# A change to a kernel

A Trainium2 kernel in raw Bass. Each change is traced through the code before it is run; then its result is given, and at the end why.

## The inputs

From the reference program:

~~~python
kernel_name = 'mk_adaln_d1_jaxref_r8_71baa8'
_drawn_inputs = setup_inputs
def setup_inputs(seed: int=0):
    np.random.seed(seed)
    _w = jnp.asarray
    def _L0_attn_setup():
        import jax, jax.numpy as jnp
        import numpy as np
        HIDDEN = 256
        KEY = 256
        EPS = 1e-05
        key = jax.random.key(seed)
        k1, k2, k3 = jax.random.split(key, 3)
        B, S = (4, 256)
        x = jax.random.normal(k1, (B, S, HIDDEN), dtype=jnp.float32)
        bq = 1.0 / np.sqrt(HIDDEN)
        qkv = jax.random.uniform(k2, (HIDDEN, KEY * 3), minval=-bq, maxval=bq, dtype=jnp.float32)
        bo = 1.0 / np.sqrt(KEY)
        o_proj = jax.random.uniform(k3, (KEY, HIDDEN), minval=-bo, maxval=bo, dtype=jnp.float32)
        gamma = jnp.ones((HIDDEN,), dtype=jnp.float32)
        beta = jnp.zeros((HIDDEN,), dtype=jnp.float32)
        return {'x': x, 'qkv': qkv, 'o_proj': o_proj, 'gamma': gamma, 'beta': beta}
    _L0_attn_in = _L0_attn_setup()
    def _L0_ffn_setup():
        import jax, jax.numpy as jnp
        import numpy as np
        TOP_K = 4
        key = jax.random.key(seed)
        ks = jax.random.split(key, 8)
        B, S, D, E, H, HS = (2, 256, 256, 16, 128, 512)
        scaled = lambda k, shape, fan: jax.random.normal(k, shape, jnp.float32) * fan ** (-0.5)
        return {'x': jax.random.normal(ks[0], (B, S, D), jnp.float32), 'w_router': scaled(ks[1], (D, E), D), 'we1': scaled(ks[2], (E, D, H), D), 'we3': scaled(ks[3], (E, D, H), D), 'we2': scaled(ks[4], (E, H, D), H), 'ws1': scaled(ks[5], (D, HS), D), 'ws3': scaled(ks[6], (D, HS), D), 'ws2': scaled(ks[7], (HS, D), HS)}
    _L0_ffn_in = _L0_ffn_setup()
    _L0_c = _w((lambda *s: np.random.randn(*s).astype(np.float32) * 0.05)(2, 256))
    _L0_wmod = _w((lambda *s: np.random.randn(*s).astype(np.float32) * 0.05)(256, 6 * 256) * 256 ** (-0.5))
    _d = {'L0_attn_x': _L0_attn_in['x'], 'L0_attn_qkv': _L0_attn_in['qkv'], 'L0_attn_o_proj': _L0_attn_in['o_proj'], 'L0_attn_gamma': _L0_attn_in['gamma'], 'L0_attn_beta': _L0_attn_in['beta'], 'L0_ffn_w_router': _L0_ffn_in['w_router'], 'L0_ffn_we1': _L0_ffn_in['we1'], 'L0_ffn_we3': _L0_ffn_in['we3'], 'L0_ffn_we2': _L0_ffn_in['we2'], 'L0_ffn_ws1': _L0_ffn_in['ws1'], 'L0_ffn_ws3': _L0_ffn_in['ws3'], 'L0_ffn_ws2': _L0_ffn_in['ws2'], 'L0_c': _L0_c, 'L0_wmod': _L0_wmod}
    _x0 = _d['L0_attn_x']
    _d['L0_attn_x'] = jax.random.normal(jax.random.fold_in(jax.random.key(seed), 1), (2, 1024, 256), dtype=_x0.dtype)
    del _x0
    return _d
def setup_inputs(seed=0):
    import zlib
    import numpy as np
    out = dict(_drawn_inputs(seed))
    spreads = {'L0_attn_gamma': (1.0, 0.6), 'L0_attn_beta': (0.0, 0.8)}
    factors = {'L0_attn_qkv': 5.127,
     'L0_attn_o_proj': 5.288,
     'L0_ffn_w_router': 3.585,
     'L0_ffn_we1': 3.366,
     'L0_ffn_we3': 3.273,
     'L0_ffn_we2': 3.227,
     'L0_ffn_ws1': 7.321,
     'L0_ffn_ws3': 6.899,
     'L0_ffn_ws2': 6.845}
    for name, (base, spread) in spreads.items():
        noise = np.random.default_rng([zlib.crc32(name.encode()), seed]).standard_normal(out[name].shape)
        drawn = base * np.exp(spread * noise) if base else spread * noise
        out[name] = jnp.asarray(drawn.astype(out[name].dtype))
    for name, factor in factors.items():
        out[name] = (out[name] * factor).astype(out[name].dtype)
    return out
~~~

## The kernel

This version passes the check below. Parts that the changes do not touch are left out, as marked.

~~~python
from contextlib import ExitStack
import concourse.bass as bass
from concourse import mybir
F32 = mybir.dt.float32
F32R = mybir.dt.float32r
I32 = mybir.dt.int32
U32 = mybir.dt.uint32
ALU = mybir.AluOpType
ACT = mybir.ActivationFunctionType
AX = mybir.AxisListType
PE_ENGINE, SP_ENGINE, DVE_ENGINE = mybir.EngineType.PE, mybir.EngineType.SP, mybir.EngineType.DVE
P = 128
D = 256
DC = D // P
B, S = 2, 1024
T = B * S
NT = S // P
TILES = B * NT
# ... lines 19 to 22 left out
SH = HS // H
EX = SH + E
TB = 512
NB = T // TB
BT = TB // P
# ... lines 28 to 39 left out
ORDER = (0, 1, 2, 3, 4, 5, 8, 6, 9, 7, 10, 11, 12, 13, 14, 15)
AT = tuple(ORDER.index(tile) for tile in range(TILES))
# ... lines 42 to 52 left out
NPAIR = NTL // 2
UNITS_SH = NB * SH
RING = 4
Y_ROWS = T * (TOPK + 1) + 2 * RING * P
LOADS = ((7, 12), (0, 4), (4, 7), (12, 16))
LOAD_OF = {e: n for n, (first, end) in enumerate(LOADS) for e in range(first, end)}
def tiles_of(n):
    return range(1 if n == NPAIR - 1 else 2)
def loads_of(n):
    return sum(len(tiles_of(m)) for m in range(n % RING, n + 1, RING))
def products(n):
    return sum(1 + len(tiles_of(m)) for m in range(n + 1))
OWN = 6
RINGED = NPAIR - OWN
def own_loads():
    return sum(len(tiles_of(n)) for n in range(RINGED, NPAIR))
OWN_BEHIND = {5 + 3 * m: RINGED + m for m in range(OWN)}
# ... lines 70 to 75 stand in the diff
def end_of_place(k, b):
    if k < TOPK - 1 or GROUP_OF[b] == NG - 1:
        return k
    return TOPK + GROUP_OF[b]
ADDED_AHEAD = {NPAIR - 3: NB - 1, NPAIR - 2: 0, NPAIR - 1: 1}
def slot_of(tile):
    if tile < NT:
        return tile
    return tile if tile < NT + BT else tile - NT - BT
UNITS_OF = [index // BT + 1 for index in (index_of(t) for t in range(TILES))]
UNITS = sum(UNITS_OF)
def units_of(t):
    first, i = sum(UNITS_OF[:t]), index_of(t)
# ... lines 89 to 92 left out
def token_runs():
    runs = []
    for t, tile in enumerate(ORDER):
# ... lines 96 to 114 left out
for _group in (g for s in range(FIRST, LAST + 2) for g in norms_of(s)):
    _count = len(set(POWERS.values())) + 1
# ... lines 117 to 120 left out
UNITS_FIRST = 12
QUERY_FIRST = {1: 3, 2: 3, 3: 1}
def adaln_block(nc, x, qkv, o_proj, gamma, beta, w_router, we1, we3, we2, ws1, ws3, ws2, c_in, wmod, out):
# ... lines 124 to 126 left out
    with ctx:
# ... lines 128 to 133 left out
        def at(name, where, shape, dt=F32):
            return nc.alloc_sbuf_tensor_at(name, list(shape), dt, offset=ORIGIN + 4 * where)
# ... lines 136 to 159 left out
        rows_c = at("rows_c", SCR + 512, [B * DC, P])
        rows_gb = at("rows_gb", SCR + 640, [2 * DC, P])
        mask_raw = at("mask_raw", SCR + 1280, [P, P])
        RP = A + 12800
        rpool = at("rpool", RP, [P, Bq + 17408 - RP], F32R)
        w_hi_r = at("w_hi_routed", Bq + 3072, [P, E, WX], F32R)
        act_g = at("act_g", Bq + 15360, [P, 2, TB])
        act_t = at("act_t", Bq + 15360, [P, TAIL, TB])
        act_kept = at("act_kept", C + 2048, [P, TB])
        gated = at("gated", Bq + 16384, [P, BT, D])
        def unit(n):
            if n < UNITS_FIRST:
                return 2 * (n % 2), act_g[:, n % 2, :]
# ... lines 173 to 179 stand in the diff
            return max(n - TAIL, UNITS_FIRST - 1)
        h2T_hi = at("h2T_hi", C, [P, NB, DC, TB], F32R)
        h2T_lo = at("h2T_lo", C + 4096, [P, NB, DC, TB], F32R)
        xT_hi = at("xT_hi", C, [P, 2, 2, DC, P], F32R)
        gT_hi = at("gT_hi", C + 1024, [P, 2, 2, P], F32R)
        r_silu = at("r_silu", C + 1536, [P, 2, 2, H])
        xT_lo = at("xT_lo", C + 4096, [P, 2, 2, DC, P], F32R)
        gT_lo = at("gT_lo", C + 5120, [P, 2, 2, P], F32R)
        r_g = at("r_g", C + 5632, [P, 2, 2, H])
        x1 = at("x1", X1, [P, TILES, D])
        hrow = at("hrow", HR, [P, TILES, ROW])
        hrow_i = hrow[:].bitcast(I32)
        empty = at("empty", HR + (TILES - 1) * ROW, [P, ROW])
        xs = at("xs", HR, [P, RING, 2, ROW])
        xs_own = [at(f"xs_own{n}", where, [P, ROW]) for n, where in enumerate(
# ... lines 195 to 198 left out
        y_in = [at(f"y_in{k}", where, [P, TILES, D]) for k, where in enumerate(
# ... lines 200 to 202 left out
        ident = sb("ident", [P, P])
# ... lines 204 to 211 left out
        earlier = sb("earlier", [P, P])
# ... lines 213 to 255 left out
        def r_part(at_, n):
            return rpool[:, at_:at_ + n]
# ... lines 258 to 272 left out
        def vq(v0, q0, t):
            at = v_at(v0, ORDER[t])
            apart = q0 + t % 2 * D - at
            return r_part(at, 2 * apart).rearrange("p (two x) -> p two x", two=2)[:, :, 0:D]
# ... lines 277 to 283 left out
        ps = ctx.enter_context(nc.psum_tensor("ps", [P, 8, BANK], F32))
# ... lines 285 to 292 left out
        def pv_side(t, at_, n):
            bank = Y1 if t == TILES - 1 else 2 * (t % 2) + 1
            return ps[:, bank, at_:at_ + n]
# ... lines 296 to 300 left out
        s_out = sem("out_stored")
# ... lines 302 to 312 left out
        tl = {n: sem("t_" + n) for n in (
            "bn1", "stat1", "u", "h", "bn2", "stat2", "xlo", "negmax", "vqlo", "ptlo", "rinv", "x1", "bn3", "stat3",
# ... lines 315 to 333 left out
        s_ab, s_y, s_silu, s_g, s_gated, s_shared = (sem(n) for n in (
# ... lines 335 to 338 left out
        s_rxT, s_rxhi, s_rxlo, s_rgu, s_rsilu, s_rg, s_rgT, s_rghi, s_rglo, s_rdown, s_ry = (sem("r_" + n) for n in (
            "xT", "xhi", "xlo", "gate_up", "silu", "g", "gT", "ghi", "glo", "down", "y"))
        s_yin = [[sem(f"y_in{k}_{b}") for b in range(NB)] for k in (1, 2, 3)]
        s_mark_const, s_marks = sem("mark_const"), sem("marks")
        s_sum, s_scaled, s_done = sem("sums"), sem("rows_scaled"), sem("tiles_done")
        x_t = x.rearrange("b (i p) d -> b i p d", p=P)
        out_t = out.rearrange("b (i p) d -> (b i) p d", p=P)
        def load_routed(eng, first, end, sem_):
            for c in range(DC):
                rows = slice(c * P, (c + 1) * P)
                for w, to in ((we1, w1_at(c)), (we3, w3_at(c))):
                    eng.dma_start(w_raw_r[:, first:end, to:to + H],
# ... lines 351 to 365 left out
        def whole(b):
            return [m[:, b * BT:(b + 1) * BT, :] for m in y_in]
        block = ctx.enter_context(nc.Block())
        @block.sync
        def _(sp):
# ... lines 371 to 398 left out
            for c in range(DC):
                rows = slice(c * P, (c + 1) * P)
# ... lines 401 to 413 left out
            for n, (first, end) in enumerate(LOADS):
# ... lines 415 to 431 left out
            def load_rows(n, of, loaded):
                for i in tiles_of(n):
                    row = sp.snap(of[i], min_val=0, max_val=XG_ROWS - P)
                    sp.dma_start(rows_of(n)[i], xg[bass.ds(row, P), :]).then_inc(loaded, 16)
            for n in range(RINGED):
# ... lines 437 to 445 left out
                if n in OWN_BEHIND:
                    m = OWN_BEHIND[n]
                    sp.load(own_place, places[0:1, 2 * m:2 * m + 2])
                    if m == RINGED:
                        sp.wait_ge(s_y, UNITS_FIRST)
                        sp.wait_ge(s_shared, UNITS_FIRST // SH)
                    load_rows(m, own_place, s_own)
            for k in range(TOPK):
                for b in (3, 0, 1, 2) if k < TOPK - 1 else range(NB):
                    if b == 3 or k == TOPK - 1:
                        for r in range(RING):
                            sp.wait_ge(s_back[r], counts[end_of_place(k, b), r])
                    first = (1 + k) * T + b * TB
                    sp.dma_start(whole(b)[k], yb[first:first + TB, :].rearrange("(p t) d -> p t d", t=BT)
                                 ).then_inc(s_yin[max(k, 1) - 1][b], 16)
            for b in range(NB - 1):
# ... lines 462 to 474 stand in the diff
            nc.gpsimd.memset(ident[:], 1.0).then_inc(s_const, 1)
            nc.gpsimd.memset(mask_raw[:], 0.0).then_inc(s_const, 1)
            nc.gpsimd.memset(minus_half[:], -0.5).then_inc(s_const, 1)
            pool.wait_ge(s_const, 3)
            pool.wait_ge(s_eps, 1)
            nc.gpsimd.affine_select(out=ident[:], in_=ident[:], compare_op=ALU.is_equal, fill=0.0, base=0,
                                    pattern=[[-1, P]], channel_multiplier=1).then_inc(s_const, 1)
            nc.gpsimd.affine_select(out=mask_raw[:], in_=mask_raw[:], compare_op=ALU.is_ge, fill=MASKED,
                                    base=0, pattern=[[-1, P]], channel_multiplier=1).then_inc(s_const, 1)
            nc.gpsimd.memset(empty[:], 0.0).then_inc(s_empty, 1)
            def router_constants():
                nc.gpsimd.memset(ones[:], 1.0).then_inc(s_ones2, 1)
                nc.gpsimd.memset(earlier[:], 1.0).then_inc(s_ones2, 1)
# ... lines 488 to 506 left out
            def inverse_std(group):
                (n, t), count = group[0], POWERS[group[0]]
                norms, j = slice(n - 1, group[-1][0]), place_of(n, t)
# ... lines 510 to 513 left out
                nc.gpsimd.tensor_tensor(v, mv[:, norms, j, 1], eps[:].broadcast_to(wide), ALU.add).then_inc(s_veps, 1)
# ... lines 515 to 518 left out
            def mean_shift(n, t):
                j = place_of(n, t)
                inverted(pool, n, t)
                nc.gpsimd.tensor_scalar(shift[:, n - 1, t % 4:t % 4 + 1], mv[:, n - 1, j, 0:1],
                                        rstd[:, n - 1, j:j + 1], -1.0, ALU.mult, ALU.mult
                                        ).then_inc(tl[f"shift{n}"], 1)
            def residual(t):
# ... lines 526 to 528 left out
                mine = x1[:, ORDER[t], :]
                nc.gpsimd.tensor_tensor(mine, h[:, t % 2, :], mod_a[:, row_of(t), 2 * D:3 * D], ALU.mult
                                        ).then_inc(tl["rmul"], 1)
                done(pool, "rmul", t)
                nc.gpsimd.tensor_tensor(mine, mine, x_in[:, t % 4, :], ALU.add
# ... lines 534 to 547 left out
            for s in range(FIRST, LAST + 2):
                if -3 < s < 0:
                    residual(s + 3)
                for m, group in enumerate(norms_of(s)):
# ... lines 552 to 581 left out
        def _(act):
# ... lines 583 to 602 left out
            nc.scalar.activation(ident_r[:], ident[:], ACT.Copy).then_inc(s_constr, 1)
# ... lines 604 to 638 left out
            def silu_step(n):
# ... lines 640 to 643 left out
                elif n != UNITS_FIRST:
                    act.wait_ge(s_y, before_unit(n) + 1)
                if n == UNITS_FIRST + 1:
                    act.wait_ge(s_shared, UNITS_FIRST // SH)
# ... lines 648 to 651 left out
            def norm2(t):
# ... lines 653 to 656 left out
                nc.scalar.activation(hrow[:, t, 0:D], x1[:, ORDER[t], :], ACT.Identity, scale=rstd[:, 2, j:j + 1],
# ... lines 658 to 682 left out
            for s in range(FIRST, LAST + 1):
# ... lines 684 to 735 left out
                if 0 <= t < TILES:
# ... lines 737 to 746 left out
                    else:
                        nc.scalar.activation(vq(V_HI, Q_HI, t), ps[:, Y1, :].rearrange("p (two x) -> p two x", two=2),
# ... lines 749 to 758 left out
                if s - 1 in RANKED_AT and s < LAST:
                    router_exp(RANKED_AT.index(s - 1))
# ... lines 761 to 772 left out
            for n in range(2, UNITS_FIRST):
# ... lines 774 to 804 left out
            silu_step(UNITS_FIRST)
# ... lines 806 to 817 left out
            for n in range(UNITS_FIRST + 1, UNITS_SH):
                silu_step(n)
        @block.vector
        def _(dve):
# ... lines 822 to 825 left out
            def modulation1(b):
                dve.wait_ge(s_mod1_mm, b + 1)
                nc.vector.tensor_copy(mod_a[:, b, 0:D], ps[:, b, 0:D]).then_inc(s_mod1, 1)
                nc.vector.tensor_scalar(mod_a[:, b, D:2 * D], ps[:, b, D:2 * D], 1.0, None, ALU.add
                                        ).then_inc(s_mod1, 1)
            gates = [0]
            def gate(dst, src, tmp):
# ... lines 833 to 835 left out
                then(nc.vector.tensor_scalar(tmp, src, 0.0, 2.0, ALU.is_ge, ALU.mult))
                if src is not dst:
                    then(nc.vector.tensor_scalar(dst, src, -1.0, GATE_FLOOR, ALU.mult, ALU.max))
# ... lines 839 to 841 left out
                else:
                    dve.wait_ge(s_gt, gates[0])
                    then(nc.vector.scalar_tensor_tensor(out=dst, in0=dst, scalar=-1.0, in1=dst, op0=ALU.mult,
# ... lines 845 to 848 left out
                return nc.vector.scalar_tensor_tensor(out=dst, in0=tmp, scalar=-1.0, in1=dst, op0=ALU.add,
                                                      op1=ALU.mult)
# ... lines 851 to 859 left out
            def wvo_gate(b):
                dve.wait_ge(s_wvo_raw, 1)
                dve.wait_ge(s_ga, b + 1)
                for c in range(DC):
                    last = nc.vector.tensor_tensor(wT_sb[:, b, c, :], wT_sb[:, 2, c, :], mod_a[:, b, 2 * D:3 * D],
                                                   ALU.mult)
# ... lines 866 to 870 left out
            def modulation2():
                dve.wait_ge(s_cols_mm, 1)
                for half in range(2):
                    for c in range(DC):
                        src = ps[:, 4, (half * DC + c) * B:(half * DC + c + 1) * B]
                        last = nc.vector.tensor_scalar(mod_cols[:, :, half, c], src, float(half), None, ALU.add)
# ... lines 877 to 894 left out
            def vq_lo(t):
# ... lines 896 to 904 left out
                nc.vector.tensor_tensor(vq(V_LO, Q_LO, t), ps[:, Y1, :].rearrange("p (two x) -> p two x", two=2),
                                        vq(V_HI, Q_HI, t).bitcast(F32), ALU.subtract).then_inc(tl["vqlo"], 1)
            def norm2_lo(t):
                b, j = divmod(ORDER[t], BT)
                done(dve, "hhi", t)
                tok = slice(j * P, (j + 1) * P)
# ... lines 911 to 929 left out
            def route_choose(g):
                mine = lg[:, g % 2]
# ... lines 932 to 934 left out
                for t in range(BT):
                    link(nc.vector.max(top8[:, t, :], mine[:, t, :]))
                settle()
                nc.vector.tensor_tensor(cw[:], mine, top8[:, :, 0:1].broadcast_to(full), ALU.subtract
                                        ).then_inc(s_shifted, 1)
                fourth = top8[:, :, TOPK - 1:TOPK].broadcast_to(full)
                link(nc.vector.tensor_tensor(above[:], mine, fourth, ALU.is_gt))
                link(nc.vector.tensor_tensor(chosen[:], mine, fourth, ALU.is_equal))
                settle()
                link(nc.vector.tensor_reduce(need[:], above[:], AX.X, ALU.add))
                link(nc.vector.tensor_tensor_scan(flat(nth), flat(reset_e), flat(chosen), 0.0, ALU.mult, ALU.add))
                settle()
                link(nc.vector.tensor_scalar(need[:], need[:], -1.0, float(TOPK), ALU.mult, ALU.add))
# ... lines 948 to 950 left out
                link(nc.vector.tensor_tensor(chosen[:], chosen[:], nth[:], ALU.mult))
                settle()
                nc.vector.tensor_tensor(chosen[:], chosen[:], above[:], ALU.add).then_inc(s_chosen, 1)
            def route_count(g):
                dve.wait_ge(s_chosen, g + 1)
                link(nc.vector.tensor_tensor_scan(flat(nth), flat(reset_e), flat(chosen), 0.0, ALU.mult, ALU.add))
                link(nc.vector.tensor_reduce(in_group[:], chosen[:].rearrange("p t e -> p e t"), AX.X, ALU.add))
                settle()
                link(nc.vector.tensor_tensor(picked[:], nth[:], chosen[:], ALU.mult))
                nc.vector.tensor_tensor(carry[:, g + 1, :], carry[:, g, :], in_group[:, :, 0], ALU.add
                                        ).then_inc(s_carry, 1)
                dve.wait_ge(s_carry, g + 1)
            def rank_read(g):
# ... lines 964 to 967 left out
                nc.vector.tensor_tensor(above[:], src.rearrange("p (t e) -> p t e", e=E),
                                        region[:].rearrange("p (t e) -> p t e", t=1).broadcast_to(full), ALU.add
                                        ).then_inc(s_rank_read, 1)
            def route_slots(g):
                tiles = slice(g * BT, (g + 1) * BT)
                def end_of(m, i):
                    return m[:, tiles, D:ROW].rearrange("p t (e two) -> p t e two", two=2)[:, :, :, i]
                link(nc.vector.scalar_tensor_tensor(
                    out=end_of(hrow_i, 0), in0=nth[:], scalar=float(T),
                    in1=tok_at[:, tiles].rearrange("p (t e) -> p t e", e=1).broadcast_to(full),
                    op0=ALU.mult, op1=ALU.add))
                dve.wait_ge(s_rexp, g + 1)
                link(nc.vector.tensor_tensor(cw[:], cw[:], chosen[:], ALU.mult))
                settle()
                link(nc.vector.tensor_reduce(total[:], cw[:], AX.X, ALU.add))
                dve.wait_ge(s_rank_read, g + 1)
                for k in range(TOPK):
                    link(nc.vector.scalar_tensor_tensor(out=matched[:, k, :], in0=flat(picked), scalar=float(k + 1),
                                                        in1=flat(above), op0=ALU.is_equal, op1=ALU.mult))
# ... lines 987 to 989 left out
                link(nc.vector.scalar_tensor_tensor(out=end_of(hrow, 1), in0=cw[:], scalar=TOPK / (TOPK + 1.0),
                                                    in1=total[:].broadcast_to(full), op0=ALU.mult, op1=ALU.mult))
                settle()
                with nc.allow_low_precision(reason="whole numbers, one of each sum is not nought"):
                    nc.vector.tensor_reduce(slot_u[:, tiles, :].rearrange("p t k -> p k t"),
                                            matched[:].rearrange("p k (t e) -> p k t e", e=E), AX.X, ALU.add
                                            ).then_inc(s_slots, 1)
            def route_places():
# ... lines 998 to 1006 left out
                link(nc.vector.tensor_reduce(tiles_of.rearrange("p (e m) -> p e m", m=1), over[:], AX.X, ALU.add))
# ... lines 1008 to 1010 left out
                link(nc.vector.tensor_tensor_scan(upto, ones[:, 0:E], tiles_of, 0.0, ALU.mult, ALU.add))
# ... lines 1012 to 1017 left out
                link(nc.vector.tensor_reduce(tv[:, 0:1], past, AX.X, ALU.add))
                settle()
                link(nc.vector.tensor_tensor(a1, own, from_, ALU.mult))
                link(nc.vector.tensor_tensor(a2, own, count, ALU.mult))
                settle()
                link(nc.vector.tensor_reduce(tv[:, 1:2], a1, AX.X, ALU.add))
                link(nc.vector.tensor_reduce(tv[:, 2:3], a2, AX.X, ALU.add))
                settle()
                link(nc.vector.tensor_scalar(tv[:, 3:4], lane[:], tv[:, 1:2], float(P), ALU.subtract, ALU.mult))
# ... lines 1027 to 1030 left out
                link(nc.vector.tensor_scalar(tv[:, 7:8], tv[:, 6:7], 2.0, float(D), ALU.mult, ALU.add))
# ... lines 1032 to 1034 left out
                link(nc.vector.scalar_tensor_tensor(out=tv[:, 5:6], in0=tv[:, 0:1], scalar=float(CAP), in1=tv[:, 4:5],
                                                    op0=ALU.mult, op1=ALU.add))
                nc.vector.tensor_tensor(tv[:, 8:9], tv[:, 3:4], tv[:, 4:5], ALU.subtract).then_inc(s_tv, 1)
            def route_marks():
# ... lines 1039 to 1045 left out
                link(nc.vector.tensor_reduce(last_tile[:, TOPK:ENDS, :], begun_of, AX.X, ALU.add))
                settle()
                link(nc.vector.tensor_scalar(last_tile[:, TOPK:ENDS, 0], last_tile[:, TOPK:ENDS, 0],
                                             tb[:, 3, E - 1:E], None, ALU.add))
                settle()
                dve.wait_ge(s_mark_const, 1 + RING)
                for first, end in ((0, TOPK), (TOPK, ENDS)):
# ... lines 1053 to 1058 left out
                    link(nc.vector.tensor_reduce(passed[:, first:end, :],
                                                 begun.rearrange("p (k r n) -> p k r n", k=n, r=RING), AX.X, ALU.add))
                    settle()
                nc.vector.scalar_tensor_tensor(out=marks[:], in0=passed[:], scalar=32.0,
                                               in1=sent_all[:].broadcast_to((P, ENDS, RING)),
                                               op0=ALU.mult, op1=ALU.min).then_inc(s_marks, 1)
            def route_tables():
# ... lines 1066 to 1075 left out
                link(nc.vector.tensor_tensor(aside[:, 0, :], aside[:, 0, :], spare[:], ALU.mult))
# ... lines 1077 to 1085 left out
            def g_step(n):
                bank, whole = unit(n)
                dve.wait_ge(s_silu, n + 1)
                nc.vector.scalar_tensor_tensor(out=whole, in0=whole, scalar=1.0 / (TOPK + 1), in1=ps[:, bank + 1, :],
                                               op0=ALU.mult, op1=ALU.mult).then_inc(s_g, 1)
            def shared_out(b):
                dve.wait_ge(s_y, SH * (b + 1))
# ... lines 1093 to 1097 left out
                for i in range(2):
                    nc.vector.tensor_tensor(gated[:, i * BT // 2:(i + 1) * BT // 2, :],
                                            ps[:, 4 + i, :].rearrange("p (t d) -> p t d", d=D), gate_, ALU.mult
                                            ).then_inc(s_gated, 1)
                dve.wait_ge(s_gated, 2 * (b + 1))
                mine = x1[:, b * BT:(b + 1) * BT, :]
                done(dve, "z2", max(AT[b * BT:(b + 1) * BT]))
                nc.vector.tensor_tensor(mine, mine, gated[:], ALU.add).then_inc(s_shared, 1)
            sums = [0]
            def then(ins):
                sums[0] += 1
                ins.then_inc(s_sum, 1)
            def summed():
                dve.wait_ge(s_sum, sums[0])
            def add_place(b, k):
                y = whole(b)
                dve.wait_ge(s_yin[k - 1][b], 32 if k == 1 else 16)
                if k > 1:
                    summed()
                then(nc.vector.tensor_tensor(y[0], y[0], y[k], ALU.add))
            def gate_of(b, n):
                return gate_b[:, b * TB // S:b * TB // S + 1, :].broadcast_to((P, n, D))
            def scale(b):
                y = whole(b)[0]
                summed()
                nc.vector.tensor_tensor(y, y, gate_of(b, BT), ALU.mult).then_inc(s_scaled, 1)
            def finish(b):
                mine = x1[:, b * BT:(b + 1) * BT, :]
# ... lines 1126 to 1141 stand in the diff
                nc.vector.tensor_tensor(x1[:, ORDER[t], :], h[:, t % 2, :], mod_a[:, row_of(t), 2 * D:3 * D], ALU.mult
                                        ).then_inc(tl["rmul"], 1)
            def residual_added(t):
                done(dve, "rmul", t)
                nc.vector.tensor_tensor(x1[:, ORDER[t], :], x1[:, ORDER[t], :], x_in[:, t % 4, :], ALU.add
                                        ).then_inc(tl["resid"], 1)
            def stats1(a):
                dve.wait_ge(s_x[a % 4], (a // 4 + 1) * 16)
                stats(1, x_in[:, a % 4, :], a)
            def norm1_centred(c):
                done(dve, "stat1", c)
                done(dve, "resid", c - 2)
                done(dve, "xn", c - 2)
                if index_of(c) == 0:
                    dve.wait_ge(s_mod1, 2 * (row_of(c) + 1))
                nc.vector.scalar_tensor_tensor(out=h[:, c % 2, :], in0=x_in[:, c % 4, :],
                                               scalar=mv[:, 0, c % 4, 0:1], in1=mod_a[:, row_of(c), D:2 * D],
                                               op0=ALU.subtract, op1=ALU.mult).then_inc(tl["u"], 1)
            def norm1_scaled(c):
                inverted(dve, 1, c)
                done(dve, "u", c)
                nc.vector.scalar_tensor_tensor(out=h[:, c % 2, :], in0=h[:, c % 2, :],
                                               scalar=rstd[:, 0, c % 4:c % 4 + 1], in1=mod_a[:, row_of(c), 0:D],
                                               op0=ALU.mult, op1=ALU.add).then_inc(tl["h"], 1)
# ... lines 1166 to 1203 left out
            for s in range(0, LAST + 1):
# ... lines 1205 to 1231 left out
                if 0 <= t < TILES:
                    done(dve, "exp", t)
                    done(dve, "x1", t - 4)
# ... lines 1235 to 1241 left out
                if 0 <= t < TILES:
                    if t in RANKED_AT:
                        rank_read(RANKED_AT.index(t))
# ... lines 1245 to 1249 left out
                    nc.vector.scalar_tensor_tensor(out=x1[:, ORDER[t], :], in0=pv_out(t),
                                                   scalar=rinv[:, t % 4:t % 4 + 1], in1=x1[:, ORDER[t], :],
                                                   op0=ALU.mult, op1=ALU.add).then_inc(tl["x1"], 1)
# ... lines 1253 to 1256 left out
                if 0 <= t < TILES:
                    done(dve, "x1", t)
                    stats(3, x1[:, ORDER[t], :], t)
# ... lines 1260 to 1275 left out
                if s in RANKED_AT:
                    route_choose(RANKED_AT.index(s))
                if s in RANKED_AT:
                    route_count(RANKED_AT.index(s))
                if s - 1 in RANKED_AT:
                    route_slots(RANKED_AT.index(s - 1))
# ... lines 1282 to 1297 left out
            for n in range(SH, UNITS_FIRST):
# ... lines 1299 to 1333 left out
            def g_rows(n):
                dve.wait_ge(s_rsilu, n + 1)
                dve.wait_ge(s_kept, kept(n))
                of = slice(2 * n, 2 * n + len(tiles_of(n)))
                nc.vector.tensor_tensor(dest[:, of], ends[:, n, 0:len(tiles_of(n)), 0].bitcast(I32),
                                        aside[:, 0, of], ALU.max).then_inc(s_rg, 1)
                for i in tiles_of(n):
                    nc.vector.scalar_tensor_tensor(out=r_g[:, n % 2, i, :], in0=r_silu[:, n % 2, i, :],
                                                   scalar=ends[:, n, i, 1:2],
                                                   in1=ps[:, n % 2, i * D + H:(i + 1) * D], op0=ALU.mult,
                                                   op1=ALU.mult).then_inc(s_rg, 1)
            g_step(UNITS_FIRST)
            x_lo_rows(0)
            shared_out(UNITS_FIRST // SH - 1)
            for n in range(NPAIR + 1):
                if n in ADDED_AHEAD:
                    add_place(ADDED_AHEAD[n], 1)
                if n < NPAIR:
                    g_rows(n)
                if n == 0:
                    x_lo_rows(1)
                if n + 2 < NPAIR:
# ... lines 1356 to 1365 stand in the diff
            finish(0)
            add_place(1, 3)
            g_step(UNITS_FIRST + 2)
            scale(1)
            finish(1)
            add_place(2, 3)
# ... lines 1372 to 1381 stand in the diff
                nc.tensor.matmul(dst, w[0], x_[0], start=first, stop=False)
                nc.tensor.matmul(dst, w[0], x_[1], start=False, stop=False)
                return nc.tensor.matmul(dst, w[1], x_[0], start=False, stop=last)
            def modulation(dst, n0, n1, b):
                for c in range(DC):
                    last = nc.tensor.matmul(dst, silu_c[:, b, c:c + 1].broadcast_to((P, P)), wmod_sb[:, c, n0:n1],
                                            start=(c == 0), stop=(c == DC - 1))
                return last
            def turning(count):
                for _ in range(count):
                    nc.tensor.matmul(ps[:, X0, 0:P], eps[:].broadcast_to((P, P)), eps[:].broadcast_to((P, P)),
                                     start=True, stop=True)
            def rows_turned(rows, at_):
                nc.tensor.transpose(ps[:, 3, D + at_:D + at_ + 4], rows[:], ident[0:4, 0:4]).then_inc(s_turned, 1)
# ... lines 1396 to 1405 left out
            for m, bank in ((0, 6), (1, 7), (2, 5)):
                for k in range(DC):
                    for c in range(DC):
                        last = nc.tensor.transpose(ps[:, bank, k * D + c * P:k * D + (c + 1) * P],
                                                   qkv_sb[:, c, m * D + k * P:m * D + (k + 1) * P], ident[:])
# ... lines 1411 to 1433 left out
            def modulation2():
                pe.wait_ge(s_ld_wmod[2], 16)
                for half in range(2):
                    for m in range(DC):
                        n0 = (3 + half) * D + m * P
                        for c in range(DC):
                            last = nc.tensor.matmul(ps[:, 4, (half * DC + m) * B:(half * DC + m + 1) * B],
# ... lines 1441 to 1445 left out
            def transpose_back(t):
# ... lines 1447 to 1451 left out
                if t < TILES:
                    for c in range(DC):
                        last = nc.tensor.transpose(ps[:, Y0, c * P:(c + 1) * P], hrow[:, t, c * P:(c + 1) * P],
                                                   ident[:])
                if t > 0:
                    for c in range(DC):
                        last = nc.tensor.transpose(ps[:, Y0, D + c * P:D + (c + 1) * P], h2f[:, (t - 1) % 2, c, :],
                                                   ident[:])
                last.then_inc(tl["h2T"], 1)
            def logits(t, to):
# ... lines 1462 to 1464 left out
                for c in range(DC):
                    last = nc.tensor.matmul(to, h2f[:, t % 2, c, :], wr[:, c, :], start=(c == 0), stop=(c == DC - 1))
                return last
            def rank(g, to):
# ... lines 1469 to 1472 left out
                by_tile = to.rearrange("p (t e) -> p t e", e=E)
                nc.tensor.matmul(to, earlier[:], chosen[:].rearrange("p t e -> p (t e)"), start=True, stop=False)
# ... lines 1475 to 1479 left out
                                 start=False, stop=True).then_inc(s_rank_mm, 1)
            def tile_places():
                pe.wait_ge(s_carry, NG)
                nc.tensor.matmul(ps[:, Y1, COUNT_AT:COUNT_AT + E], ones[:], carry[:, NG, :], start=True, stop=True)
                nc.tensor.matmul(ps[:, Y1, COUNT_AT + E:COUNT_AT + E + NG - 1], ones[:],
                                 carry[:, 1:NG, E - 1:E].rearrange("p g e -> p (g e)"), start=True, stop=True)
            def tile_values():
                pe.wait_ge(s_tv, 1)
                for n, what in enumerate((5, 7, 6, 8, 2)):
                    last = nc.tensor.matmul(ps[:, Y0, n * NTL:(n + 1) * NTL], tv[:, what:what + 1].broadcast_to((P, P)),
                                            ident[:, 0:NTL], start=True, stop=True)
                last.then_inc(s_places_mm, 1)
            def gate_up(n):
# ... lines 1493 to 1499 stand in the diff
                for bank, to in ((first, w1_at), (first + 1, w3_at)):
                    if n == 0 and to is w3_at:
                        done(pe, "x1", TILES - 2)
                    for c in range(DC):
                        cols_ = slice(to(c), to(c) + H)
                        last = split3(ps[:, bank, :], (w_hi_s[:, e, cols_], w_lo_s[:, e, cols_]),
                                      (h2T_hi[:, b, c, :], h2T_lo[:, b, c, :]), c == 0, c == DC - 1)
                last.then_inc(s_ab, 1)
            def down(n, tiles=range(BT)):
                b, e = divmod(n, SH)
                pe.wait_ge(s_g, n + 1)
# ... lines 1511 to 1517 stand in the diff
                                            skip_group_check=True)
                if BT - 1 in tiles or n == UNITS_SH - 1:
# ... lines 1520 to 1531 stand in the diff
                    modulation1()
                    gate_a()
                if s == 0:
                    gate_b(0)
                    gate_b(1)
                t = s - 1
                if 0 <= t < TILES:
                    if t == 0:
                        pe.wait_ge(s_cols, 1)
                    if t == 1:
                        pe.wait_ge(s_gb_raw, 1)
                    done(pe, "exp", t)
                    for u, first, n in units_of(t):
                        done(pe, "ptlo", u - 2)
                        for j in range(n):
                            last = nc.tensor.transpose(ps[:, X0 + u % 2, j * P:(j + 1) * P],
                                                       probs[:, t % 2, (first + j) * P:(first + j + 1) * P], ident[:])
                        last.then_inc(tl["pT"], 1)
                t = s
                if 0 <= t < TILES:
# ... lines 1552 to 1562 left out
                    for first in range(0, i + 1, BT):
# ... lines 1564 to 1566 left out
                        if first > 0:
                            done(pe, "x1", t - 2)
                        four, keys = slot_of(row0 + first) // BT, slice(0, (end - first) * P)
# ... lines 1570 to 1578 left out
                if 0 <= t < TILES:
# ... lines 1580 to 1585 left out
                    for c in range(DC):
                        last = nc.tensor.transpose(ps[:, Y0, c * P:(c + 1) * P], xn[:, t % 2, c * P:(c + 1) * P],
                                                   ident[:])
# ... lines 1589 to 1592 left out
                if 0 <= t < TILES:
                    done(pe, "xf", t)
                    done(pe, "vqlo", t - 1)
                    mine = [keys_of(m, t) for m in (xnT_hi, xnT_lo)]
                    def values(bank):
                        done(pe, "xlo", t)
                        if index_of(t) == 0:
                            pe.wait_ge(s_wvo_lo, row_of(t) + 1)
                        for c in range(DC):
                            last = split3(ps[:, bank, 0:D], [m[:, c, :] for m in mine],
                                          (wvo_hi[:, row_of(t), c, :], wvo_lo[:, row_of(t), c, :]), c == 0, c == DC - 1)
                        return last
# ... lines 1605 to 1611 left out
                    if t in QUERY_FIRST:
# ... lines 1613 to 1615 left out
                        done(pe, "x1", t - 3)
                        values(QUERY_FIRST[t]).then_inc(tl["vq"], 1)
                    else:
                        queries()
                        values(Y1).then_inc(tl["vq"], 1)
# ... lines 1621 to 1624 left out
                if 0 <= t < TILES:
                    done(pe, "x1", t - 2)
# ... lines 1627 to 1630 left out
                    if t in RANKED_AT:
                        rank(RANKED_AT.index(t), pv_side(t, RANK_AT, BT * E))
# ... lines 1633 to 1649 left out
            def last_logits(t):
                done(pe, "x1", TILES - 1)
# ... lines 1652 to 1656 left out
            def load_experts(first, end, to):
                pe.load(expert[2 * to:2 * (to + end - first)], places[0:1, 2 * NTL + 2 * first:2 * NTL + 2 * end])
            transpose_back(TILES - 2)
            down(0)
            last_logits(TILES - 3)
            for n in range(2, UNITS_FIRST):
                gate_up(n)
                if n == 2:
                    last_logits(TILES - 2)
                    transpose_back(TILES - 1)
                    down(1)
# ... lines 1668 to 1677 left out
                if n == UNITS_FIRST - HELD // 8:
                    pe.wait_ge(s_places, 3)
                if n >= UNITS_FIRST - HELD // 8:
                    first = 8 * (n - UNITS_FIRST) + HELD
                    load_experts(first, first + 8, first)
                if n >= 4:
                    down(n - 2)
            down(UNITS_FIRST - 2)
            gate_up(UNITS_FIRST)
# ... lines 1687 to 1690 left out
            def rows_back(n):
# ... lines 1692 to 1694 left out
                for i in tiles_of(n):
                    for c in range(DC):
                        last = nc.tensor.transpose(ps[:, 6 + n % 2, (i * DC + c) * P:(i * DC + c + 1) * P],
                                                   rows_of(n)[i][:, c * P:(c + 1) * P], ident[:])
                last.then_inc(s_rxT, 1)
            def rows_gate_up(n, of):
                pe.wait_ge(s_rxlo, n + 1)
                if n < 2:
                    pe.wait_ge(s_g, UNITS_FIRST + 1)
# ... lines 1704 to 1706 left out
                for i in tiles_of(n):
                    for c in range(DC):
                        last = split3(ps[:, n % 2, i * D:(i + 1) * D],
                                      (xT_hi[:, n % 2, i, c, :], xT_lo[:, n % 2, i, c, :]),
                                      (row(w_hi_r, of[i], c * D, (c + 1) * D), row(w_lo_r, of[i], c * D, (c + 1) * D)),
                                      c == 0, c == DC - 1)
                last.then_inc(s_rgu, 1)
            def g_back(n):
                pe.wait_ge(s_rg, products(n))
                if n < 2:
                    pe.wait_ge(s_g, UNITS_FIRST)
                for i in tiles_of(n):
                    last = nc.tensor.transpose(ps[:, 2 + n % 2, i * P:(i + 1) * P], r_g[:, n % 2, i, :], ident[:])
                last.then_inc(s_rgT, 1)
            def rows_down(n, of):
# ... lines 1722 to 1724 left out
                else:
                    pe.wait_ge(s_gated, 2 * (UNITS_FIRST // SH))
                for i in tiles_of(n):
                    last = split3(ps[:, 4 + n % 2, i * D:(i + 1) * D], (gT_hi[:, n % 2, i, :], gT_lo[:, n % 2, i, :]),
                                  (row(w_hi_r, of[i], W2, WX), row(w_lo_r, of[i], W2, WX)), True, True)
                last.then_inc(s_rdown, 1)
            down(UNITS_FIRST - 1, range(0, BT // 2))
            rows_back(0)
            down(UNITS_FIRST - 1, range(BT // 2, BT))
            rows_back(1)
            of = {}
            for n in range(NPAIR + 2):
                done_pairs = n - 2
                if done_pairs > 0 and done_pairs % 8 == 0 and HELD + done_pairs <= NPAIR:
                    load_experts(HELD + done_pairs - 8, HELD + done_pairs, done_pairs - 8)
                if n < NPAIR:
                    of[n] = experts_of(n)
                    rows_gate_up(n, of[n])
                if n + 2 < NPAIR:
                    rows_back(n + 2)
                if 0 <= n - 1 < NPAIR:
                    g_back(n - 1)
                if 0 <= n - 2:
                    rows_down(n - 2, of[n - 2])
# ... lines 1749 to 1763 stand in the diff
def kernel(**inputs):
    import numpy as _np
    import concourse.bacc as _bacc
    from concourse import mybir as _mybir
    from concourse.bass_utils import run_bass_kernel_spmd as _run
    nc = _bacc.Bacc("TRN2", target_bir_lowering=False, num_devices=1)
    arrays, args = {}, []
    for name in _INS:
        a = _np.ascontiguousarray(inputs[name])
        arrays[f"in_{name}_dram"] = a
        args.append(nc.dram_tensor(f"in_{name}_dram", a.shape, _mybir.dt.from_np(a.dtype), kind="ExternalInput").ap())
    for i, (shape, dtype) in enumerate(_OUTS):
        dt = _mybir.dt.from_np(_np.dtype(dtype))
# ... lines 1777 to 1780 left out
~~~

## The check

Each version is built for the chip and then run in the instruction-level simulator with its race detector on. The run must end, and the outputs must be finite and agree with the reference within bounds. A version can fail by a data race, a semaphore race, a deadlock, NaN or inf, wrong values, a read of memory that it has not written, or a refusal by the build. The simulator fills memory that was never written with NaN and refuses most reads of bytes that still belong to an earlier tile.

## Change 1, to the kernel above

~~~diff
--- before.py
+++ after.py
@@ -70,6 +70,7 @@
 def kept(n):
     return sum(len(tiles_of(m)) for m in range(n + 1))
 TAIL = 3
+LAST_PIECES = (range(0, 2), range(2, 3), range(3, 4))
 NG = TILES // BT
 GROUP_OF = [max(AT[b * BT:(b + 1) * BT]) // BT for b in range(NB)]
 ENDS = TOPK + NG - 1
@@ -173,7 +174,11 @@
             if n == UNITS_FIRST:
                 return 0, act_kept[:]
             m = (n - UNITS_FIRST) % TAIL
-            return (0, 2, 6)[m], act_t[:, m, :]
+            return (2, 2, 6)[m], act_t[:, m, :]
+        def into(n, j, tiles=1):
+            if n >= UNITS_FIRST and j == BT - 1:
+                return ps[:, 0, 0:D]
+            return ps[:, 4 + j // 2, j % 2 * D:(j % 2 + tiles) * D]
         def before_unit(n):
             if n < UNITS_FIRST:
                 return n - 2
@@ -462,13 +467,13 @@
                 sp.wait_ge(s_done, b + 1)
                 for t in range(b * BT, (b + 1) * BT):
                     sp.dma_start(out_t[t], x1[:, t, :]).then_inc(s_out, 16)
-            for i in range(2):
-                sp.wait_ge(s_done, NB + i)
-                two = slice((2 * NB - 2 + i) * BT // 2, (2 * NB - 1 + i) * BT // 2)
-                sp.dma_start(out_t[two].rearrange("t p d -> p t d"), x1[:, two, :]).then_inc(s_out, 16)
+            for n, piece in enumerate(LAST_PIECES):
+                sp.wait_ge(s_done, NB + n)
+                of = slice((NB - 1) * BT + piece[0], (NB - 1) * BT + piece[-1] + 1)
+                sp.dma_start(out_t[of].rearrange("t p d -> p t d"), x1[:, of, :]).then_inc(s_out, 16)
             for r in range(RING):
                 sp.wait_ge(s_back[r], 16 * loads_of(NPAIR - RING + r))
-            sp.wait_ge(s_out, 16 * (TILES - 2))
+            sp.wait_ge(s_out, 16 * (TILES - BT + len(LAST_PIECES)))
         @block.gpsimd
         def _(pool):
             nc.gpsimd.memset(eps[:], EPS).then_inc(s_eps, 1)
@@ -1126,16 +1131,19 @@
                 dve.wait_ge(s_shared, b + 1)
                 dve.wait_ge(s_scaled, b + 1)
                 nc.vector.tensor_tensor(mine, mine, whole(b)[0], ALU.add).then_inc(s_done, 1)
-            def last_shared(i):
-                dve.wait_ge(s_y, UNITS_SH - 1 + 2 * i)
-                nc.vector.tensor_tensor(gated[:, (1 - i) * BT // 2:(2 - i) * BT // 2, :],
-                                        ps[:, 4 + i, :].rearrange("p (t d) -> p t d", d=D), gate_of(NB - 1, BT // 2),
-                                        ALU.mult).then_inc(s_gated, 1)
-            def last_rows(i):
-                j = 2 * NB - 2 + i
-                mine = x1[:, j * BT // 2:(j + 1) * BT // 2, :]
-                dve.wait_ge(s_gated, 2 * (NB - 1) + i + 1)
-                nc.vector.tensor_tensor(mine, mine, gated[:, (1 - i) * BT // 2:(2 - i) * BT // 2, :], ALU.add
+            def last_shared(n, piece):
+                first, m = piece[0], len(piece)
+                to = (first + BT // 2) % BT
+                dve.wait_ge(s_y, UNITS_SH - 1 + n + (BT - 1 in piece))
+                nc.vector.tensor_tensor(gated[:, to:to + m, :],
+                                        into(UNITS_SH - 1, first, m).rearrange("p (t d) -> p t d", d=D),
+                                        gate_of(NB - 1, m), ALU.mult).then_inc(s_gated, 1)
+            def last_rows(n, piece):
+                first = (NB - 1) * BT + piece[0]
+                to = (piece[0] + BT // 2) % BT
+                mine = x1[:, first:first + len(piece), :]
+                dve.wait_ge(s_gated, 2 * (NB - 1) + n + 1)
+                nc.vector.tensor_tensor(mine, mine, gated[:, to:to + len(piece), :], ALU.add
                                         ).then_inc(s_done, 1)
             def residual_scaled(t):
                 done(dve, "resid", t - 1)
@@ -1356,10 +1364,11 @@
                     x_lo_rows(n + 2)
                 if 0 <= n - 1:
                     g_rows_lo(n - 1)
+            add_place(NB - 1, 2)
             add_place(2, 1)
             add_place(0, 2)
+            add_place(1, 2)
             g_step(UNITS_FIRST + 1)
-            add_place(1, 2)
             add_place(2, 2)
             add_place(0, 3)
             scale(0)
@@ -1372,10 +1381,9 @@
             g_step(UNITS_FIRST + 3)
             scale(2)
             finish(2)
-            last_shared(0)
-            last_rows(0)
-            last_shared(1)
-            last_rows(1)
+            for n, piece in enumerate(LAST_PIECES):
+                last_shared(n, piece)
+                last_rows(n, piece)
         @block.tensor
         def _(pe):
             def split3(dst, w, x_, first, last):
@@ -1493,7 +1501,7 @@
                 b, e = divmod(n, SH)
                 pe.wait_ge(s_wlo_s, min(e, n) + 1)
                 if n >= 2:
-                    pe.wait_ge(s_g, before_unit(n) + 1)
+                    pe.wait_ge(s_g, (n - 2 if n == UNITS_SH - 1 else before_unit(n)) + 1)
                 elif n == 1:
                     done(pe, "exp", TILES - 1)
                 first = unit(n)[0]
@@ -1511,7 +1519,7 @@
                 for j in tiles:
                     if e == 0 and 0 < b < NB - 1 and j % 2 == 0:
                         pe.wait_ge(s_gated, 2 * (b - 1) + j // 2 + 1)
-                    to = ps[:, 4 + j // 2, j % 2 * D:(j % 2 + 1) * D]
+                    to = into(n, j)
                     tok = slice(j * P, (j + 1) * P)
                     last = nc.tensor.matmul(to, unit(n)[1][:, tok], w_raw_s[:, e, W2:WX],
                                             start=(e == 0 and b < NB - 1 and j % 2 == 0), stop=(e == SH - 1),
@@ -1520,12 +1528,12 @@
                     last.then_inc(s_y, 1)
             def place_sum(k, first):
                 if k == 0:
-                    pe.wait_ge(s_sum, list(ADDED_AHEAD.values()).index(NB - 1) + 1)
+                    pe.wait_ge(s_sum, len(ADDED_AHEAD) + 1)
                 else:
                     pe.wait_ge(s_yin[k - 1][NB - 1], 16)
                 for j in range(BT):
-                    nc.tensor.matmul(ps[:, 4 + j // 2, j % 2 * D:(j % 2 + 1) * D], ident[:],
-                                     y_in[k][:, (NB - 1) * BT + j, :], start=(first and j % 2 == 0), stop=False,
+                    nc.tensor.matmul(into(UNITS_SH - 1, j), ident[:],
+                                     y_in[k][:, (NB - 1) * BT + j, :], start=(first and j != 1), stop=False,
                                      skip_group_check=True)
             for s in range(FIRST, LAST + 1):
                 if s == -1:
@@ -1749,15 +1757,14 @@
             gate_up(UNITS_FIRST + 1)
             pe.wait_ge(s_ry, NPAIR)
             place_sum(0, True)
-            place_sum(2, False)
             down(UNITS_FIRST)
             gate_up(UNITS_FIRST + 2)
             down(UNITS_FIRST + 1)
             gate_up(UNITS_FIRST + 3)
             place_sum(3, False)
-            for half in (range(0, BT // 2), range(BT // 2, BT)):
-                down(UNITS_FIRST + 2, half)
-                down(UNITS_FIRST + 3, half)
+            for piece in LAST_PIECES:
+                down(UNITS_FIRST + 2, piece)
+                down(UNITS_FIRST + 3, piece)
 _INS = ['L0_attn_x', 'L0_attn_qkv', 'L0_attn_o_proj', 'L0_attn_gamma', 'L0_attn_beta', 'L0_ffn_w_router',
         'L0_ffn_we1', 'L0_ffn_we3', 'L0_ffn_we2', 'L0_ffn_ws1', 'L0_ffn_ws3', 'L0_ffn_ws2', 'L0_c', 'L0_wmod']
 _OUTS = [((B, S, D), 'float32')]
~~~

### Trace

1. The diff, in order.
 - `LAST_PIECES` is new: tiles 0-1, tile 2, tile 3 of the last block.
 - `unit(15)` moves from banks 0/1 to 2/3. `into` sends tile 3 of units 12 to 15 to bank 0.
 - SP stores three pieces instead of two halves and waits for 16 * (TILES - BT + 3) on `s_out`.
 - `last_shared` and `last_rows` work per piece, touching `gated`, `s_y`, `s_gated` and `s_done`.
 - DVE gains `add_place(NB - 1, 2)`; `add_place(1, 2)` moves ahead of `g_step(UNITS_FIRST + 1)`.
 - `gate_up(15)` waits for another `s_g` value; `down` and `place_sum` use `into`.
 - `place_sum(0)` waits for a later `s_sum` and has new start flags. `place_sum(2)` is removed, and the last downs go by piece.

2. Sizes. `BT = TB // P` = 4, `NB` = 4, `TILES` = 16. `UNITS_FIRST // SH` and `UNITS_SH = NB * SH`, with HS 512 and H 128, give SH = 4 and 16 units. With three act slots at (n - 12) % TAIL, TAIL = 3, units 13, 14 and 15 get m = 1, 2, 0: banks 2, 6, 2 and slots 1, 2, 0. The first tuple entry was used by unit 15 alone, since unit 12 returns early with bank 0.

3. Does unit 15 overwrite banks 2/3 while unit 13 is still being read? `gate_up(15)` waits `s_g` >= (15 - 2) + 1 = 14. The fourteenth increment is `g_step(13)`, which reads bank 3 and itself waits `s_silu` >= 14, so ACT's read of bank 2 is over. The old rule would have given 13, by itself too early for the new bank. `down(13)`, directly before `gate_up(15)`, already waits for `s_g` 14, and the new line repeats it. `g_step(15)` takes `bank + 1` = 3 from the same `unit`, and act slot 0 is still separate from slot 1.

4. Is bank 0 free when `place_sum(0, True)` starts there? The latest earlier users are unit 12 and the routed pairs, `ps[:, n % 2, ...]`. Routed gate-up waits `s_g` >= 13, so unit 12's readers finished. The reads of the last pairs come before `s_rg`, which `g_back` waits for, then `rows_down`, then `s_ry`. PE runs `pe.wait_ge(s_ry, NPAIR)` directly before `place_sum`, so the readers are done. Afterwards `gate_up(14)` writes 6/7 and `gate_up(15)` 2/3, and neither touches bank 0.

5. Start flags. `first and j != 1` starts j = 0 (bank 4), j = 2 (bank 5) and j = 3 (bank 0). Tile 1 has no start, but tile 0's start cleared bank 4's bits, so it overwrites its columns; the Trainium skill's PSUM page says a `first_mm` clears bits over the whole bank in the written quadrants. Each bank is thus started once. Units 12 to 15 have b = 3, so `b < NB - 1` is false and no down restarts anything. `place_sum(3, False)` only accumulates. All writers of tile 3 go through `into` with n >= 12, so its sum lives in bank 0 throughout.

6. Does `s_sum` >= 4 mean what the dropped `place_sum(2)` needs? The DVE loop's `ADDED_AHEAD` adds are (3,1), (0,1), (1,1): counts 1, 2, 3. The next add is `add_place(NB - 1, 2)`: it waits `s_yin[1][3]` >= 16, then `summed()` at 3, then makes 4. So at 4, `y_in[0]` for block 3 holds places 0, 1 and 2. Place 3 comes by `place_sum(3)` with its own load wait. No place is lost or doubled, and no later DVE line writes block 3 of `y_in[0]`. The increments all come from DVE, and the fourth waits for the first three, so no other set of increments meets the value.

7. Can the earlier `add_place` calls lock? The DVE line waits for SP's load k = 2, b = 3, which waits only on `s_back`. DVE has already issued `g_rows` and `g_rows_lo` for every pair in the loop before. PE reaches `s_ry` without any later DVE line: `gate_up(13)` needs only `s_g` >= 12. `add_place(1, 2)` ahead of `g_step(13)` needs load k = 2, b = 1, and the printed SP load loop has no wait on `s_g` or `s_y`. PE then waits at `place_sum(0)` for `s_sum` 4, which precedes `g_step(13)`; `down(12)` needs `s_g` 13, already issued. No cycle closes.

8. `s_y` by hand. Units 0 to 11 give 12, `down(12)` 13, `down(13)` 14. Piece 0: unit 14 without `BT - 1` gives none, unit 15 gives 15. Piece 1: again only unit 15, 16. Piece 2: unit 14 contains tile 3, 17; unit 15, 18. The DVE waits are 15 + n + (3 in piece): 15, 16, 18. They agree, including the extra increment of the last piece.

9. Does `gated` overwrite live act data? `act_t` spans Bq+15360 to Bq+16896; `gated` starts at Bq+16384. So unit 14's slot, 512 elements, lies under `gated` tiles 0 and 1. Piece 0 writes to = 2, tiles 2:4, from Bq+16896: clear. Piece 1 writes to = (2 + 2) % 4 = 0, which holds unit 14's tokens 0 to 255; those were read by piece 0's downs, before `s_y` 16. `down(14, [3])` may be running and reads tokens 384 to 511, which is `gated[1]`. Bytes are disjoint. Piece 2 writes to = 1 after `s_y` 18, when that read is over. The rotation closes it.

10. Bank conflicts in the tail. DVE reads bank 4 while PE writes bank 5 then 0; DVE reads bank 5 while PE writes bank 0; the last read of bank 0 has no PE work after it. The PSUM page forbids two engines in one bank and quadrant; the move of tile 3 out of bank 5 is what separates piece 1's read from piece 2's matmuls. `into(15, 0, 2)` is bank 4, 0:512; `into(15, 2, 1)` is bank 5, 0:256; `into(15, 3, 1)` is bank 0, 0:256. Each splits by D into 2, 1 and 1 tiles, matching `gate_of`.

11. Remaining counts. `s_gated` is 6 after three `shared_out` calls, then 7, 8, 9; `last_rows` waits 6 + n + 1. `s_done`: three finishes, then 4, 5, 6; SP waits 4, 5, 6. `s_out`: 12 single tiles plus 3 pieces = 15 increments of 16, and 16 * (16 - 4 + 3) = 240. Slices 12:14, 14:15, 15:16 cover the block once. No new engine or memory pairing arises: DVE takes one PSUM input, and PE reads SBUF `y_in`.

12. Does holding `down(12)` behind the fourth sum expose `act_kept` to a later load? The y_in addresses are left out. The removed `place_sum(2)` already held `down(12)` behind `s_yin[1][3]`, and SP's further loads never waited on `down(12)`, so no new ordering is lost there.

13. Forecast: the riskiest new accesses are bank 0's accumulation, closed by `s_ry` >= NPAIR, and `gated[0]` over unit 14's data, closed by `s_y` >= 16 with the tile rotation. All counts agree; the version is expected to pass.

Verdict before the run: it passes the check (chance of passing: 90 in 100).

### Result

The version passed the check. It also gave the right result on a Trainium2 chip.

## Why change 1 passed

A near version failed with a data race:

~~~text
PsumBankConflict: PSUM bank conflict (core 0): DVE READ(ps) and the earlier PE WRITE(ps) both use PSUM bank 5, partitions 0-31, and nothing orders them: the earlier instruction is PE instruction #2023 and engine DVE is only synchronized with PE instructions through #2021.
Prior Instruction I-9923 :  PE Matmult wait:S[g]>=16 out=[dt.float32@ps_set+2816:[[4096, 128], [1, 256]]] in=[dt.float32@w_raw_shared_49_set+2816:[[3072, 128], [1, 256]], dt.float32@act_t_71_set+384:[[1536, 128], [1, 128]]] start_tensor_calc=False stop_tensor_calc=True tile_size=(128, 128) tile_position=(0, 0)  update:S[down_mm]++1
[cut]
~~~

From that version to this one:

~~~diff
--- before.py
+++ after.py
@@ -175,5 +175,9 @@
                 return 0, act_kept[:]
             m = (n - UNITS_FIRST) % TAIL
-            return (0, 2, 6)[m], act_t[:, m, :]
+            return (2, 2, 6)[m], act_t[:, m, :]
+        def into(n, j, tiles=1):
+            if n >= UNITS_FIRST and j == BT - 1:
+                return ps[:, 0, 0:D]
+            return ps[:, 4 + j // 2, j % 2 * D:(j % 2 + tiles) * D]
         def before_unit(n):
             if n < UNITS_FIRST:
@@ -1132,7 +1136,6 @@
                 to = (first + BT // 2) % BT
                 dve.wait_ge(s_y, UNITS_SH - 1 + n + (BT - 1 in piece))
-                at_ = first % 2 * D
                 nc.vector.tensor_tensor(gated[:, to:to + m, :],
-                                        ps[:, 4 + first // 2, at_:at_ + m * D].rearrange("p (t d) -> p t d", d=D),
+                                        into(UNITS_SH - 1, first, m).rearrange("p (t d) -> p t d", d=D),
                                         gate_of(NB - 1, m), ALU.mult).then_inc(s_gated, 1)
             def last_rows(n, piece):
@@ -1499,5 +1502,5 @@
                 pe.wait_ge(s_wlo_s, min(e, n) + 1)
                 if n >= 2:
-                    pe.wait_ge(s_g, before_unit(n) + 1)
+                    pe.wait_ge(s_g, (n - 2 if n == UNITS_SH - 1 else before_unit(n)) + 1)
                 elif n == 1:
                     done(pe, "exp", TILES - 1)
@@ -1517,5 +1520,5 @@
                     if e == 0 and 0 < b < NB - 1 and j % 2 == 0:
                         pe.wait_ge(s_gated, 2 * (b - 1) + j // 2 + 1)
-                    to = ps[:, 4 + j // 2, j % 2 * D:(j % 2 + 1) * D]
+                    to = into(n, j)
                     tok = slice(j * P, (j + 1) * P)
                     last = nc.tensor.matmul(to, unit(n)[1][:, tok], w_raw_s[:, e, W2:WX],
@@ -1530,6 +1533,6 @@
                     pe.wait_ge(s_yin[k - 1][NB - 1], 16)
                 for j in range(BT):
-                    nc.tensor.matmul(ps[:, 4 + j // 2, j % 2 * D:(j % 2 + 1) * D], ident[:],
-                                     y_in[k][:, (NB - 1) * BT + j, :], start=(first and j % 2 == 0), stop=False,
+                    nc.tensor.matmul(into(UNITS_SH - 1, j), ident[:],
+                                     y_in[k][:, (NB - 1) * BT + j, :], start=(first and j != 1), stop=False,
                                      skip_group_check=True)
             for s in range(FIRST, LAST + 1):
~~~

It holds because tile 3 of units 12 to 15 now accumulates in its own bank: `into` returns `ps[:, 0, 0:D]` for `j == BT - 1`. DVE can then read tile 2 in bank 5 once `s_y` reaches 16, while PE goes on to tile 3.

The near version kept tile 3 in bank 5. Its message names a PE write at `ps_set+2816`, which is column 256 of bank 5, with input at `act_t_71_set+384` and a wait for 16 on `g`: `down(15)` of tile 3. DVE was synchronized only through #2021, likely piece 1's last matmul, and the write is #2023. The read is likely piece 1's `last_shared`; the message prints no columns for it. The deciding rule is one of bank and quadrant, not bytes. It comes from the message and from the Trainium skill's PSUM page, which counts disjoint columns as a collision too.

Bank 0 is free because `pe.wait_ge(s_ry, NPAIR)` precedes `place_sum(0, True)`, and unit 15's gate-up moved to banks 2/3. That reuse is held by a wait for `s_g` 14, already passed in `down(13)` and repeated by `n - 2 if n == UNITS_SH - 1`. `first and j != 1` starts bank 0 once.

The trace in hindsight. The forecast was right, and step 10 decided it: moving tile 3 out of bank 5 separates piece 1's read from piece 2's matmuls, which is what the near run failed on. Steps 3 to 5 closed the costs of that move: banks 2/3, bank 0 and the start flags.

Step 7 is false where it says `gate_up(13)` "needs only `s_g` >= 12": the same function also waits `s_wlo_s` >= 2, as e = 1. `gate_up(1)` waited for that same value earlier, so the conclusion stands.

Step 12 rested on left-out `y_in` addresses; the pass shows no race there in the simulator, and the chip gave the right result.

To carry over. When a final drain is split into smaller pieces, check for each piece which PSUM bank the consumer reads while TensorE writes the next piece, since disjoint columns of one bank and quadrant still collide; then recheck the free-bank waits and start flags of any bank taken over.
